# Building the first-window membership masks of the attention phase on the Scalar engine instead of the Vector engine

A Trainium2 kernel in raw Bass, reviewed for correctness before it was run.

## The reference

~~~python
import numpy as np
import jax
import jax.numpy as jnp
def _softmax(x, axis=-1):
    return jax.nn.softmax(x, axis=axis)
def _gelu(x):
    return jax.nn.gelu(x, approximate=True)
def _silu(x):
    return jax.nn.silu(x)
def _sigmoid(x):
    return jax.nn.sigmoid(x)
def _layernorm(x, axis=-1, eps=1e-05):
    m = jnp.mean(x, axis=axis, keepdims=True)
    v = jnp.var(x, axis=axis, keepdims=True)
    return (x - m) / jnp.sqrt(v + eps)
def _scatter_add(tgt, idx, src, axis=0):
    return tgt.at[idx].add(src)
def _segment_sum(src, seg, n):
    return jax.ops.segment_sum(src, seg, n)
kernel_name = 'mk_gnn_ffn_d2_gnn_r8_9b8248'
def setup_inputs(seed: int=0):
    np.random.seed(seed)
    _w = jnp.asarray
    def _rec_inputs():
        import jax
        import jax.numpy as jnp
        _gk = jax.random.key(seed)
        x = -0.0003713 + 1 * jax.random.normal(jax.random.fold_in(_gk, 1), (6250, 256), jnp.float32)
        src = jax.random.randint(jax.random.fold_in(_gk, 2), (100000,), 0, 6250, jnp.int32)
        dst = jnp.minimum((6250 * jax.random.uniform(jax.random.fold_in(_gk, 3), (100000,)) ** 2.0).astype(jnp.int32), 49999)
        _o = jnp.argsort(dst, stable=True)
        src = src[_o]
        dst = dst[_o]
        edge_attr_128 = -5.16925e-05 + 1.00005 * jax.random.normal(jax.random.fold_in(_gk, 11), (100000, 128), jnp.float32)
        return (x, src, dst, edge_attr_128)
    x, src, dst, edge_attr_128 = _rec_inputs()
    def _L0_gnn_setup():
        import jax, jax.numpy as jnp
        import numpy as np
        N_NODES = 6250
        N_EDGES = 200000
        H_SIZE = 256
        HEADS = 8
        HEAD_DIM = H_SIZE // HEADS
        NEG_SLOPE = 0.2
        key = jax.random.key(seed)
        k_x, k_e, k_w, k_as, k_ad, k_b = jax.random.split(key, 6)
        x = jax.random.normal(k_x, (N_NODES, H_SIZE), dtype=jnp.float32)
        edge_index = jax.random.randint(k_e, (2, N_EDGES), 0, N_NODES, dtype=jnp.int64)
        scale = 1.0 / np.sqrt(H_SIZE)
        W = jax.random.normal(k_w, (H_SIZE, HEADS, HEAD_DIM), dtype=jnp.float32) * scale
        att_src = jax.random.normal(k_as, (HEADS, HEAD_DIM), dtype=jnp.float32) * scale
        att_dst = jax.random.normal(k_ad, (HEADS, HEAD_DIM), dtype=jnp.float32) * scale
        bias = jnp.zeros((H_SIZE,), dtype=jnp.float32)
        return {'x': x, 'edge_index': edge_index, 'W': W, 'att_src': att_src, 'att_dst': att_dst, 'bias': bias}
    _L0_gnn_all = _L0_gnn_setup()
    _L0_gnn_in = {k: v for k, v in _L0_gnn_all.items() if k in ('W', 'att_src', 'att_dst', 'bias')}
    del _L0_gnn_all
    def _L0_ffn_setup():
        import jax, jax.numpy as jnp
        import numpy as np
        E = 8
        K = 2
        D = 256
        H = 512
        DOUT = 256
        EPS = 1e-05
        key = jax.random.key(seed)
        ks = jax.random.split(key, 9)
        s = 0.02
        return {'x': jax.random.normal(ks[0], (4, 1024, D), jnp.float32), 'gamma': 1.0 + 0.05 * jax.random.normal(ks[1], (D,), jnp.float32), 'beta': 0.05 * jax.random.normal(ks[2], (D,), jnp.float32), 'Wr': 0.01 * jax.random.normal(ks[3], (D, E), jnp.float32), 'br': jnp.zeros((E,), jnp.float32), 'W1': s * jax.random.normal(ks[4], (E, D, H), jnp.float32), 'b1': s * jax.random.normal(ks[5], (E, H), jnp.float32), 'W2': s * jax.random.normal(ks[6], (E, H, DOUT), jnp.float32), 'b2': s * jax.random.normal(ks[7], (E, DOUT), jnp.float32)}
    _L0_ffn_all = _L0_ffn_setup()
    _L0_ffn_in = {k: v for k, v in _L0_ffn_all.items() if k in ('gamma', 'beta', 'Wr', 'br', 'W1', 'b1', 'W2', 'b2')}
    del _L0_ffn_all
    def _L1_gnn_setup():
        import jax, jax.numpy as jnp
        import numpy as np
        N_NODES = 6250
        N_EDGES = 100000
        IN_DIM = 256
        OUT_DIM = 256
        EDGE_DIM = 128
        BN_EPS = 1e-05
        key = jax.random.key(seed)
        ks = jax.random.split(key, 10)
        s = lambda d: 1.0 / np.sqrt(d)
        return {'x': jax.random.normal(ks[0], (N_NODES, IN_DIM), dtype=jnp.float32), 'edge_index': jax.random.randint(ks[1], (2, N_EDGES), 0, N_NODES, dtype=jnp.int64), 'edge_attr': jax.random.normal(ks[2], (N_EDGES, EDGE_DIM), dtype=jnp.float32), 'W_edge': jax.random.uniform(ks[3], (EDGE_DIM, IN_DIM), jnp.float32, -s(EDGE_DIM), s(EDGE_DIM)), 'b_edge': jnp.zeros((IN_DIM,), jnp.float32), 'W1': jax.random.uniform(ks[4], (IN_DIM, OUT_DIM), jnp.float32, -s(IN_DIM), s(IN_DIM)), 'b1': jnp.zeros((OUT_DIM,), jnp.float32), 'W2': jax.random.uniform(ks[5], (OUT_DIM, OUT_DIM), jnp.float32, -s(OUT_DIM), s(OUT_DIM)), 'b2': jnp.zeros((OUT_DIM,), jnp.float32), 'eps': jnp.float32(0.0), 'gamma': jnp.ones((OUT_DIM,), jnp.float32), 'beta': jnp.zeros((OUT_DIM,), jnp.float32)}
    _L1_gnn_all = _L1_gnn_setup()
    _L1_gnn_in = {k: v for k, v in _L1_gnn_all.items() if k in ('W_edge', 'b_edge', 'W1', 'b1', 'W2', 'b2', 'eps', 'gamma', 'beta')}
    del _L1_gnn_all
    def _L1_ffn_setup():
        import jax, jax.numpy as jnp
        import numpy as np
        E, D, H, TOP_K = (6, 256, 256, 2)
        ROUTER_H = D // 2
        key = jax.random.key(seed)
        ks = jax.random.split(key, 12)
        s = 1.0 / np.sqrt(D)
        sh = 1.0 / np.sqrt(H)
        sr = 1.0 / np.sqrt(ROUTER_H)
        return {'features': jax.random.normal(ks[0], (8, 512, D), dtype=jnp.float32), 'router_w1': jax.random.uniform(ks[1], (D, ROUTER_H), jnp.float32, -s, s), 'router_b1': jnp.zeros((ROUTER_H,), jnp.float32), 'router_w2': jax.random.uniform(ks[2], (ROUTER_H, E), jnp.float32, -sr, sr), 'router_b2': jnp.zeros((E,), jnp.float32), 'expert_w1': jax.random.uniform(ks[3], (E, D, H), jnp.float32, -s, s), 'expert_b1': jnp.zeros((E, H), jnp.float32), 'expert_w2': jax.random.uniform(ks[4], (E, H, H), jnp.float32, -sh, sh), 'expert_b2': jnp.zeros((E, H), jnp.float32), 'expert_w3': jax.random.uniform(ks[5], (E, H, D), jnp.float32, -sh, sh), 'expert_b3': jnp.zeros((E, D), jnp.float32)}
    _L1_ffn_all = _L1_ffn_setup()
    _L1_ffn_in = {k: v for k, v in _L1_ffn_all.items() if k in ('router_w1', 'router_b1', 'router_w2', 'router_b2', 'expert_w1', 'expert_b1', 'expert_w2', 'expert_b2', 'expert_w3', 'expert_b3')}
    del _L1_ffn_all
    return {'x': x, 'src': src, 'dst': dst, 'edge_attr_128': edge_attr_128, 'L0_gnn_W': _L0_gnn_in['W'], 'L0_gnn_att_src': _L0_gnn_in['att_src'], 'L0_gnn_att_dst': _L0_gnn_in['att_dst'], 'L0_gnn_bias': _L0_gnn_in['bias'], 'L0_ffn_gamma': _L0_ffn_in['gamma'], 'L0_ffn_beta': _L0_ffn_in['beta'], 'L0_ffn_Wr': _L0_ffn_in['Wr'], 'L0_ffn_br': _L0_ffn_in['br'], 'L0_ffn_W1': _L0_ffn_in['W1'], 'L0_ffn_b1': _L0_ffn_in['b1'], 'L0_ffn_W2': _L0_ffn_in['W2'], 'L0_ffn_b2': _L0_ffn_in['b2'], 'L1_gnn_W_edge': _L1_gnn_in['W_edge'], 'L1_gnn_b_edge': _L1_gnn_in['b_edge'], 'L1_gnn_W1': _L1_gnn_in['W1'], 'L1_gnn_b1': _L1_gnn_in['b1'], 'L1_gnn_W2': _L1_gnn_in['W2'], 'L1_gnn_b2': _L1_gnn_in['b2'], 'L1_gnn_eps': _L1_gnn_in['eps'], 'L1_gnn_gamma': _L1_gnn_in['gamma'], 'L1_gnn_beta': _L1_gnn_in['beta'], 'L1_ffn_router_w1': _L1_ffn_in['router_w1'], 'L1_ffn_router_b1': _L1_ffn_in['router_b1'], 'L1_ffn_router_w2': _L1_ffn_in['router_w2'], 'L1_ffn_router_b2': _L1_ffn_in['router_b2'], 'L1_ffn_expert_w1': _L1_ffn_in['expert_w1'], 'L1_ffn_expert_b1': _L1_ffn_in['expert_b1'], 'L1_ffn_expert_w2': _L1_ffn_in['expert_w2'], 'L1_ffn_expert_b2': _L1_ffn_in['expert_b2'], 'L1_ffn_expert_w3': _L1_ffn_in['expert_w3'], 'L1_ffn_expert_b3': _L1_ffn_in['expert_b3']}
def reference(x, src, dst, edge_attr_128, L0_gnn_W, L0_gnn_att_src, L0_gnn_att_dst, L0_gnn_bias, L0_ffn_gamma, L0_ffn_beta, L0_ffn_Wr, L0_ffn_br, L0_ffn_W1, L0_ffn_b1, L0_ffn_W2, L0_ffn_b2, L1_gnn_W_edge, L1_gnn_b_edge, L1_gnn_W1, L1_gnn_b1, L1_gnn_W2, L1_gnn_b2, L1_gnn_eps, L1_gnn_gamma, L1_gnn_beta, L1_ffn_router_w1, L1_ffn_router_b1, L1_ffn_router_w2, L1_ffn_router_b2, L1_ffn_expert_w1, L1_ffn_expert_b1, L1_ffn_expert_w2, L1_ffn_expert_b2, L1_ffn_expert_w3, L1_ffn_expert_b3):
    import jax
    import jax.numpy as jnp
    def _L0_gnn_ref(x, edge_index, W, att_src, att_dst, bias):
        import jax, jax.numpy as jnp
        import numpy as np
        N_NODES = 6250
        N_EDGES = 200000
        H_SIZE = 256
        HEADS = 8
        HEAD_DIM = H_SIZE // HEADS
        NEG_SLOPE = 0.2
        N = x.shape[0]
        h = jnp.einsum('nf,fhd->nhd', x, W)
        a_src = jnp.sum(h * att_src, axis=-1)
        a_dst = jnp.sum(h * att_dst, axis=-1)
        src = edge_index[0]
        dst = edge_index[1]
        e = jax.nn.leaky_relu(a_src[src] + a_dst[dst], NEG_SLOPE)
        e_max = jax.ops.segment_max(e, dst, num_segments=N)
        e_exp = jnp.exp(e - e_max[dst])
        denom = jax.ops.segment_sum(e_exp, dst, num_segments=N)
        alpha = e_exp / (denom[dst] + 1e-16)
        msg = h[src] * alpha[:, :, None]
        out = jax.ops.segment_sum(msg, dst, num_segments=N)
        out = out.reshape(N, -1) + bias
        return jax.nn.relu(out)
    def _L0_ffn_ref(x, gamma, beta, Wr, br, W1, b1, W2, b2):
        import jax, jax.numpy as jnp
        import numpy as np
        E = 8
        K = 2
        D = 256
        H = 512
        DOUT = 256
        EPS = 1e-05
        mu = jnp.mean(x, axis=-1, keepdims=True)
        var = jnp.mean(jnp.square(x - mu), axis=-1, keepdims=True)
        xn = (x - mu) * jax.lax.rsqrt(var + EPS) * gamma + beta
        logits = jnp.einsum('bsd,de->bse', xn, Wr) + br
        top_vals, top_idx = jax.lax.top_k(logits, K)
        w = jax.nn.softmax(top_vals, axis=-1)
        w_full = jnp.einsum('bsk,bske->bse', w, jax.nn.one_hot(top_idx, E, dtype=w.dtype))
        y = jnp.zeros(x.shape[:-1] + (DOUT,), x.dtype)
        for e in range(E):
            h = jax.nn.gelu(jnp.einsum('bsd,dh->bsh', xn, W1[e]) + b1[e], approximate=False)
            y_e = jnp.einsum('bsh,hd->bsd', h, W2[e]) + b2[e]
            y = y + y_e * w_full[..., e, None]
        return y
    def _L1_gnn_ref(x, edge_index, edge_attr, W_edge, b_edge, W1, b1, W2, b2, eps, gamma, beta):
        import jax, jax.numpy as jnp
        import numpy as np
        N_NODES = 6250
        N_EDGES = 100000
        IN_DIM = 256
        OUT_DIM = 256
        EDGE_DIM = 128
        BN_EPS = 1e-05
        src, dst = (edge_index[0], edge_index[1])
        e = edge_attr @ W_edge + b_edge
        msg = jax.nn.relu(x[src] + e)
        agg = jax.ops.segment_sum(msg, dst, num_segments=x.shape[0])
        h = (1.0 + eps) * x + agg
        h = jax.nn.relu(h @ W1 + b1) @ W2 + b2
        mean = jnp.mean(h, axis=0)
        var = jnp.var(h, axis=0)
        h = (h - mean) * jax.lax.rsqrt(var + BN_EPS) * gamma + beta
        return jax.nn.relu(h)
    def _L1_ffn_ref(features, router_w1, router_b1, router_w2, router_b2, expert_w1, expert_b1, expert_w2, expert_b2, expert_w3, expert_b3):
        import jax, jax.numpy as jnp
        import numpy as np
        E, D, H, TOP_K = (6, 256, 256, 2)
        ROUTER_H = D // 2
        rh = jax.nn.relu(features @ router_w1 + router_b1)
        expert_logits = jax.nn.softmax(rh @ router_w2 + router_b2, axis=-1)
        top_w, top_i = jax.lax.top_k(expert_logits, TOP_K)
        routing_weights = jax.nn.softmax(top_w, axis=-1)
        h1 = jax.nn.relu(jnp.einsum('bsd,edh->bseh', features, expert_w1) + expert_b1)
        h2 = jax.nn.relu(jnp.einsum('bseh,ehf->bsef', h1, expert_w2) + expert_b2)
        expert_out = jnp.einsum('bsef,efo->bseo', h2, expert_w3) + expert_b3
        sel = jnp.take_along_axis(expert_out, top_i[:, :, :, None], axis=2)
        combined = jnp.sum(sel * routing_weights[..., None], axis=2)
        return combined
    edge_index = jnp.stack([src, dst])
    x = x + _L0_gnn_ref(_layernorm(x, axis=-1), edge_index, L0_gnn_W, L0_gnn_att_src, L0_gnn_att_dst, L0_gnn_bias)
    x = x + _L0_ffn_ref(_layernorm(x, axis=-1)[None], L0_ffn_gamma, L0_ffn_beta, L0_ffn_Wr, L0_ffn_br, L0_ffn_W1, L0_ffn_b1, L0_ffn_W2, L0_ffn_b2)[0]
    x = x + _L1_gnn_ref(_layernorm(x, axis=-1), edge_index, edge_attr_128, L1_gnn_W_edge, L1_gnn_b_edge, L1_gnn_W1, L1_gnn_b1, L1_gnn_W2, L1_gnn_b2, L1_gnn_eps, L1_gnn_gamma, L1_gnn_beta)
    x = x + _L1_ffn_ref(_layernorm(x, axis=-1)[None], L1_ffn_router_w1, L1_ffn_router_b1, L1_ffn_router_w2, L1_ffn_router_b2, L1_ffn_expert_w1, L1_ffn_expert_b1, L1_ffn_expert_w2, L1_ffn_expert_b2, L1_ffn_expert_w3, L1_ffn_expert_b3)[0]
    return x
_drawn_inputs = setup_inputs
def setup_inputs(seed=0):
    import zlib
    import numpy as np
    out = dict(_drawn_inputs(seed))
    spreads = {'L0_gnn_bias': (0.0, 0.1),
     'L0_ffn_br': (0.0, 0.1),
     'L1_gnn_b_edge': (0.0, 0.1),
     'L1_gnn_b1': (0.0, 0.691),
     'L1_gnn_b2': (0.0, 0.8),
     'L1_gnn_gamma': (1.0, 0.2),
     'L1_gnn_beta': (0.0, 0.1),
     'L1_ffn_router_b1': (0.0, 0.1),
     'L1_ffn_router_b2': (0.0, 0.1),
     'L1_ffn_expert_b1': (0.0, 0.8),
     'L1_ffn_expert_b2': (0.0, 0.377),
     'L1_ffn_expert_b3': (0.0, 0.1)}
    factors = {'L0_gnn_att_dst': 2.929,
     'L0_ffn_gamma': 5.658,
     'L0_ffn_beta': 4.869,
     'L0_ffn_b1': 8.0,
     'L0_ffn_b2': 3.366}
    for name, (base, spread) in spreads.items():
        noise = np.random.default_rng([zlib.crc32(name.encode()), seed]).standard_normal(out[name].shape)
        drawn = base * np.exp(spread * noise) if base else spread * noise
        out[name] = jnp.asarray(drawn.astype(out[name].dtype))
    for name, factor in factors.items():
        out[name] = (out[name] * factor).astype(out[name].dtype)
    return out
~~~

## The kernel before

This version passed the check below.

Parts that the change does not touch are left out, as marked.

~~~python
import concourse.bass as bass
from concourse import mybir
from contextlib import ExitStack
fp32 = mybir.dt.float32
bf16 = mybir.dt.bfloat16
i32 = mybir.dt.int32
i16 = mybir.dt.int16
u32 = mybir.dt.uint32
ALU = mybir.AluOpType
ACT = mybir.ActivationFunctionType
AX = mybir.AxisListType
P = 128
N = 6250
D = 256
KD = D // P
E = 100000
HEADS = 8
HD = D // HEADS
NEG_SLOPE = 0.2
ED = 128
EPS = 1e-5
BIG = 1e30
NT = -(-N // P)
FULL_T = N // P
TAIL = N - FULL_T * P
CB = 8
EB = CB * P
NB = -(-E // EB)
NCH = NB * CB
LAST_E = E - (NB - 1) * EB
CQ = -(-NCH // P)
LAST_ROWS = NCH - (CQ - 1) * P
COUNT_AT, FURTHER_AT = 6, 12
BODIES_FIELD = 255
FIELD, FURTHER_FIELD = 63, (1 << 14) - 1
HC = CB // 2
BQ = P // CB
GT = 4
NG = NT // GT
GN = GT * P
ET = 2
EN = ET * P
PARTS = 3
EN_BITS = EN.bit_length() - 1
RT = 7
NR = NT // RT
NA = NT + 1
XW = D + 2
REGION = NT * P + GN
HW = HD + 1
MSG = HEADS * HW
SC = 2 * CB
NS = NCH // SC
SLOTS = 4
PT = PARTS * 2 * HEADS
VW = P + HEADS
AHEAD = 10
class Mem:
    pass
def new_semaphore(nc, mem, ctx, name):
    s = ctx.enter_context(nc.semaphore(name))
    mem.used.append(s)
    return s
def gather_semaphore(nc, mem, name):
    return mem.top.enter_context(nc.semaphore(name))
# ... lines 66 to 90 left out
def phase_front(nc, mem, a):
    WN = MSG + HEADS
    XB, HB_ = 2, 2
    with ExitStack() as ctx:
        sb = lambda n, s, d=fp32: ctx.enter_context(nc.sbuf_tensor(f"fr_{n}", s, d))
        pb = lambda n, s: ctx.enter_context(nc.psum_tensor(f"fr_{n}", s, fp32))
        sem = lambda n: new_semaphore(nc, mem, ctx, f"fr_{n}")
# ... lines 98 to 122 left out
        W = sb("W", [P, KD, WN])
# ... lines 124 to 149 left out
        HALVES = ((0, GT), (GT, RT - GT))
# ... lines 151 to 153 left out
        QUADS = [(of, q, min(4, CQ - q)) for of in range(2) for q in range(0, CQ, 4)]
# ... lines 155 to 225 left out
        def _(dve):
# ... lines 227 to 262 left out
            v.memset(raw_next[:, :, :], -1).then_inc(filled, 1)
            v.memset(mem.ones[:, :], 1.0).then_inc(zeroed, 1)
            v.memset(mem.zeros[:, :], 0.0).then_inc(zeroed, 1)
            v.memset(mem.X[:, FULL_T, :], 0.0).then_inc(zeroed, 1)
# ... lines 267 to 373 left out
            v.tensor_tensor(mem.node_of[:, :], turn_f[:, 0:NB], base_f[:, 0:NB], ALU.add).then_inc(windowed, 1)
            v.tensor_tensor(mem.key_e[:, :], rel_i[:, :], dst_i[:, :], ALU.add).then_inc(windowed, 1)
            dve.wait_ge(step, 10)
            v.tensor_scalar(plus_one[:, :], counts[:, :], 1.0, None, ALU.add).then_inc(step, 1)
# ... lines 378 to 446 left out
        def _(act):
# ... lines 448 to 471 left out
            def scaled(n, j):
                t = n * RT + j
                nc.scalar.activation(xs[:, n % XB, j, :], mem.X[:, t, :], ACT.Identity,
                                     bias=minus[:, t:t + 1], scale=mem.rstd[:, t:t + 1]).then_inc(xs_ready, 1)
            def turned(n, h, u, t0, nt):
                act.wait_ge(tr_done, u + 1)
# ... lines 478 to 505 left out
def tile_at(tensor, t, w=None):
# ... lines 507 to 509 left out
    return ap.rearrange("p a f -> p (a f)")
def col(tensor, t):
    return tensor[:, t:t + 1] if isinstance(t, int) else tensor[:, bass.ds(t, 1)]
def tile_of(first, r):
# ... lines 514 to 530 left out
def phase_node_scores(nc, mem, msg, landed):
    with ExitStack() as ctx:
        sb = lambda n, s, d=fp32: ctx.enter_context(nc.sbuf_tensor(f"ns_{n}", s, d))
        sem = lambda n: new_semaphore(nc, mem, ctx, f"ns_{n}")
# ... lines 535 to 545 left out
        ps = ctx.enter_context(nc.psum_tensor("ns_ps", [P, 2 * 512], fp32))
        ps_e = ctx.enter_context(nc.psum_tensor("ns_pse", [P, 512], fp32))
        ps_n = ctx.enter_context(nc.psum_tensor("ns_psn", [P, 512], fp32))
# ... lines 549 to 553 left out
        STEPS = 5
# ... lines 555 to 572 left out
        def _(dve):
# ... lines 574 to 576 left out
            def body(b):
                for j in range(CB):
# ... lines 579 to 584 left out
                    with dve.Fori(0, NT) as t:
                        q = c * NT + t
                        dve.wait_ge(ends_taken, 2 * c + 2)
                        nc.vector.tensor_scalar(inside[:, :], end_rows[:, 0, :], col(mem.node_id, t), None,
                                                ALU.is_equal).then_inc(inside_ready, 1)
                        dve.wait_ge(found, q + 1)
# ... lines 591 to 596 left out
                    with dve.Fori(0, NT) as t:
                        q = c * NT + t
                        dve.wait_ge(taken, c + 1)
                        nc.vector.tensor_scalar(inside[:, :], end_rows[:, 1, :], col(mem.node_id, t), None,
                                                ALU.is_equal).then_inc(step, 1)
                        dve.wait_ge(step, q * STEPS + 1)
# ... lines 603 to 638 left out
                        nc.tensor.matmul(ps_n[:, 0:HEADS], inside[:, :], tile_at(mem.a_node, t)[:, 0:HEADS],
                                         start=True, stop=True).then_inc(found, 1)
                    pe.wait_ge(spread_ready, c + 1)
                    for h in range(HEADS):
                        ins = nc.tensor.matmul(ps[:, h * P:(h + 1) * P], spread[:, h, :], mem.ident[:, :], start=True, stop=True)
                    ins.then_inc(turned, 1)
            general(pe, body)
def phase_attention(nc, mem, acc, msg, landed):
    LEAD = 3
    with ExitStack() as ctx:
        sb = lambda n, s, d=fp32: ctx.enter_context(nc.sbuf_tensor(f"at_{n}", s, d))
        sem = lambda n: new_semaphore(nc, mem, ctx, f"at_{n}")
        member = [sb(f"member{k}", [P, CB, P]) for k in range(3)]
        first_t = sb("first_t", [P, 2, EB], bf16)
        more_t = sb("more_t", [P, EB], bf16)
        dst_row = sb("dst_row", [P, 2, EB], i16)
        zeros = sb("zeros", [P, P], bf16)
        first_parts = sb("first_parts", [P, 2, 2, PT], bf16)
        more_parts = sb("more_parts", [P, 2, PT], bf16)
        resets = sb("resets", [P, 2, 2, P])
        chain_reset = sb("chain_reset", [1, 2, 2 * P])
        of_dst = sb("of_dst", [P, 2, SC, 2 * HEADS])
        score, shift, above = sb("score", [P, HEADS, SC]), sb("shift", [P, HEADS, SC]), sb("above", [P, HEADS, SC])
        run_f, run_b, run_to, run_max = (sb(n, [P, P]) for n in ("run_f", "run_b", "run_to", "run_max"))
        carry_row, carry_col = sb("carry_row", [1, 2, HEADS, SC]), sb("carry_col", [P, 2])
        bound = sb("bound", [1, 2, HEADS])
        early, fall, scale, scale_1 = (sb(n, [1, HEADS]) for n in ("early", "fall", "scale", "scale_1"))
        ps_a = ctx.enter_context(nc.psum_tensor("at_ps", [P, 3, 512], fp32))
        ps_s = ctx.enter_context(nc.psum_tensor("at_pss", [P, 2, 512], fp32))
        ps_t = ctx.enter_context(nc.psum_tensor("at_pst", [P, 512], fp32))
        ps_c = ctx.enter_context(nc.psum_tensor("at_psc", [P, 512], fp32))
        ps_r = ctx.enter_context(nc.psum_tensor("at_psr", [P, 512], fp32))
        made, taken = sem("made"), sem("taken")
        first_marked, first_spread = sem("first_marked"), sem("first_spread")
        more_marked, more_spread = sem("more_marked"), sem("more_spread")
        first_cut, more_cut = sem("first_cut"), sem("more_cut")
        scored, turned, scanned, crossed = sem("scored"), sem("turned"), sem("scanned"), sem("crossed")
        chained, carried, carry_in, turned_back = sem("chained"), sem("carried"), sem("carry_in"), sem("turned_back")
        shifted, weighted, msg_done = sem("shifted"), sem("weighted"), sem("msg_done")
        scale_in, scale_ready, scale_spread, rescaled = sem("scale_in"), sem("scale_ready"), sem("scale_spread"), sem("rescaled")
        first_ready, first_summed, first_out = sem("first_ready"), sem("first_summed"), sem("first_out")
        more_ready, more_summed, more_out = sem("more_ready"), sem("more_summed"), sem("more_out")
        slot_read = sem("slot_read")
        reset_in = [sem(f"reset_in{s}") for s in range(2)]
        chain_in = [sem(f"chain_in{s}") for s in range(2)]
        dst_in = [sem(f"dst_in{s}") for s in range(2)]
        CHAINED = 6
        turn = ps_t[:, 0:P]
        turn_back = ps_t[:, P:2 * P]
        cross = [ps_c[0:1, w * VW:w * VW + P] for w in range(2)]
        edge_of = [ps_c[0:1, w * VW + P:(w + 1) * VW] for w in range(2)]
        block = ctx.enter_context(nc.Block(no_gpsimd_drain=True))
        def heads_first(tile, h0):
            return tile[:, :, h0:h0 + HEADS].rearrange("p c h -> p h c")
        def weight_col(s):
            return msg[:, s, :, :].rearrange("p c (h w) -> p h c w", w=HW)[:, :, :, HD]
        def steps(eng, do):
            rounds = (NS - LEAD - 1) // SLOTS
            with eng.Fori(0, rounds) as i:
                for s in range(SLOTS):
# ... lines 699 to 701 left out
        def later(n, k, s, i):
            return k + n, (s + n) % SLOTS, i + (s + n) // SLOTS
        def has(n, k):
            return not isinstance(k, int) or k + n < NS
        def use_of(s, i):
            return 2 * i + s // 2 + 1
# ... lines 708 to 732 left out
        def _(dve):
            dve.sem_inc(more_spread, 1)
            dve.sem_inc(first_summed, 2)
            dve.sem_inc(first_out, 2)
            dve.sem_inc(more_out, 1)
            nc.vector.memset(zeros[:, :], 0.0).then_inc(made, 1)
            nc.vector.memset(bound[:, :, :], -BIG).then_inc(made, 1)
            dve.wait_ge(made, 2)
            def mark(dst, b, r):
                return nc.vector.scalar_tensor_tensor(dst[:, :, :], mem.iota_row[:, :].unsqueeze(1).to_broadcast([P, CB, P]),
                                                      col(mem.neg_base, r),
                                                      cols(mem.key_e, b * CB, CB).unsqueeze(2).to_broadcast([P, CB, P]),
                                                      op0=ALU.subtract, op1=ALU.is_equal)
            def mark_t(k, p):
                dve.wait_ge(dst_in[p], 16 * k + 16)
                if not isinstance(k, int) or k > 0:
                    dve.wait_ge(first_spread, 2 * k + (p - 1))
                nc.vector.tensor_scalar(first_t[:, p, :], dst_row[:, p, :], col(mem.node_of, 2 * k + p), None,
                                        ALU.is_equal).then_inc(first_marked, 1)
            def mark_more_t(k, p, pair):
                _, count, further = pair
                with dve.If(count > 1):
                    with dve.Fori(1, count) as r:
                        dve.wait_ge(more_spread, further + r)
                        nc.vector.tensor_scalar(more_t[:, :], dst_row[:, p, :], col(mem.neg_base, r), col(mem.node_of, 2 * k + p),
                                                ALU.add, ALU.is_equal).then_inc(more_marked, 1)
            def take_spread(k, s):
# ... lines 760 to 764 left out
            def scores(k, s, i):
                dve.wait_ge(landed[s], 16 * SC * (i + 1))
                dve.wait_ge(taken, k + 1)
                if not isinstance(k, int) or k > 0:
                    dve.wait_ge(shifted, 2 * k)
                nc.vector.tensor_tensor(score[:, :, :], weight_col(s), heads_first(of_dst[:, s % 2, :, :], 0), ALU.add)\
# ... lines 771 to 787 left out
            def flag(k, w):
                return mem.flags[0:1, k, w:w + 1] if isinstance(k, int) else \
                    mem.flags[0:1, bass.ds(k, 1), w:w + 1].rearrange("o k w -> o (k w)")
            def carry_over(k, s, i):
# ... lines 792 to 801 left out
                dve.wait_ge(carry_in, k + 1)
                nc.vector.tensor_tensor_scan(run_to[:, :], resets[:, s % 2, 0, :], turn, carry_col[:, 0:1],
                                             ALU.add, ALU.max).then_inc(scanned, 1)
                dve.wait_ge(scanned, 4 * k + 3)
                nc.vector.tensor_tensor_scan(run_max[:, ::-1], resets[:, s % 2, 1, ::-1], run_to[:, ::-1], carry_col[:, 1:2],
                                             ALU.add, ALU.max).then_inc(scanned, 1)
            def shift_scores(k, s, i):
                dve.wait_ge(turned_back, k + 1)
                nc.vector.tensor_tensor(above[:, :, :], turn_back.rearrange("p (h c) -> p h c", c=SC),
                                        heads_first(of_dst[:, s % 2, :, :], HEADS), ALU.max).then_inc(shifted, 1)
                dve.wait_ge(shifted, 2 * k + 1)
                nc.vector.tensor_tensor(shift[:, :, :], score[:, :, :], above[:, :, :], ALU.subtract).then_inc(shifted, 1)
            def scale_less_one(k):
                dve.wait_ge(scale_in, k + 1)
                nc.vector.tensor_scalar(scale_1[:, :], scale[:, :], 1.0, None, ALU.subtract).then_inc(scale_ready, 1)
            def mark_first(k, p):
                b = 2 * k + p
                dve.wait_ge(first_summed, b + 1)
                mark(member[p], b, 0).then_inc(first_ready, 1)
            def add_rows(bank, k, p, t):
                b = 2 * k + p
                nc.vector.scalar_tensor_tensor(tile_at(acc, t), ps_a[:, bank, 0:MSG], col(mem.in_first, b), tile_at(acc, t),
                                               op0=ALU.mult, op1=ALU.add)
                after = (t + 1).with_bounds(min_val=0, max_val=NA - 1)
                return nc.vector.scalar_tensor_tensor(tile_at(acc, after), ps_a[:, bank, 0:MSG], col(mem.in_next, b),
                                                      tile_at(acc, after), op0=ALU.mult, op1=ALU.add)
            def add_first(k, p, pairs):
                dve.wait_ge(first_out, 2 * k + p + 2)
                dve.wait_ge(first_summed, 2 * k + p + 3)
                if p == 0:
                    dve.wait_ge(rescaled, k + 1)
                add_rows(p, k, p, pairs[0]).then_inc(first_out, 1)
            def weigh(k, s, quarter):
                dve.wait_ge(weighted, k + 1)
# ... lines 836 to 846 left out
            def further_windows(k, p, pairs):
                first, count, further = pairs
                with dve.If(count > 1):
                    with dve.Fori(1, count) as r:
                        dve.wait_ge(first_out, 2 * k + 4)
                        dve.wait_ge(more_out, further + r)
                        mark(member[2], 2 * k + p, r).then_inc(more_ready, 1)
                        dve.wait_ge(more_summed, further + r)
                        add_rows(2, k, p, tile_of(first, r)).then_inc(more_out, 1)
# ... lines 856 to 865 left out
                dve.wait_ge(more_spread, further + count)
                take_spread(k, k)
            scores(0, 0, 0)
            mark_step(2)
            scan_chunks(0, 0, 0)
            scan_step(0, 0, 0)
            carry_over(0, 0, 0)
            scan_edges(0, 0, 0)
            shift_scores(0, 0, 0)
            scale_less_one(0)
            def body(k, s, i):
                nxt = later(1, k, s, i)
                pairs = two_pairs(nc, dve, mem, 2 * k)
                if has(1, k):
                    scores(*nxt)
                mark_first(k, 0)
                weigh(k, s, 0)
                if has(1, k):
                    scan_chunks(*nxt)
                if has(2, k):
                    take_spread(k + 2, (s + 2) % SLOTS)
                mark_first(k, 1)
                weigh(k, s, 1)
                if has(LEAD, k):
                    ahead = two_pairs(nc, dve, mem, 2 * k + 2 * LEAD)
                    mark_t(k + LEAD, 0)
                if has(1, k):
                    scan_step(*nxt)
                    carry_over(*nxt)
                rescale(k, pairs[0])
                weigh(k, s, 2)
                if has(1, k):
                    scan_edges(*nxt)
                weigh(k, s, 3)
                if has(LEAD, k):
                    mark_t(k + LEAD, 1)
                if has(1, k):
                    shift_scores(*nxt)
                    scale_less_one(k + 1)
# ... lines 905 to 907 left out
                further_windows(k, 1, pairs[1])
                if has(LEAD, k):
                    mark_more_t(k + LEAD, 0, ahead[0])
                    mark_more_t(k + LEAD, 1, ahead[1])
            steps(dve, body)
        @block.tensor
        def _(pe):
            pe.wait_ge(made, 2)
            def spread_scores(k, pairs, free=None):
                pe.wait_ge(taken, k)
                if free is not None:
                    nc.tensor.matmul(ps_s[:, 0, 0:HEADS], zeros[:, :], zeros[:, 0:HEADS],
                                     start=True, stop=True, skip_group_check=True).then_inc(free, 1)
# ... lines 921 to 943 left out
            def cross_chunks(k):
# ... lines 945 to 947 left out
                heads = ps_c[0:1, 0:2 * VW].rearrange("p (w v) -> p w v", v=VW)[:, :, 0:P]\
                    .rearrange("p w (h c) -> p w h c", c=SC)[:, :, :, 0]
                nc.tensor.matmul(heads, mem.ones[0:1, 0:1], bound[:, :, :], start=False, stop=True, skip_group_check=True)\
                    .then_inc(crossed, 1)
            def carry_columns(k):
# ... lines 953 to 960 left out
            def spread_scale(k):
                pe.wait_ge(scale_ready, k + 1)
                pe.wait_ge(first_ready, 2 * k + 1)
                nc.tensor.matmul(ps_r[:, 0:HEADS], member[0][0:1, 0, :], scale_1[:, :], start=True, stop=True).then_inc(scale_spread, 1)
            def products(which, k, s, p, half):
                for j in range(half * HC, (half + 1) * HC):
                    c = p * CB + j
                    ins = nc.tensor.matmul(ps_a[:, which, 0:MSG], member[which][:, j, :], msg[:, s, c, :], start=(j == 0), stop=(j == CB - 1))
                return ins
            def first_half(k, s, p, half):
                if half == 0:
                    pe.wait_ge(first_ready, 2 * k + p + 1)
                    pe.wait_ge(first_out, 2 * k + p + 1)
                pe.wait_ge(msg_done, 4 * k + 2 * p + half + 1)
                ins = products(p, k, s, p, half)
                if half == 1:
                    ins.then_inc(first_summed, 1)
            def further_windows(k, s, p, pairs):
                _, count, further = pairs
# ... lines 980 to 991 left out
            def body(k, s, i):
                if has(1, k):
                    turn_scores(k + 1)
                spread_scale(k)
                first_half(k, s, 0, 0)
                pairs = two_pairs(nc, pe, mem, 2 * k)
                if has(1, k):
                    cross_chunks(k + 1)
                first_half(k, s, 0, 1)
                if has(1, k):
                    carry_columns(k + 1)
                if has(LEAD, k):
                    ahead = two_pairs(nc, pe, mem, 2 * k + 2 * LEAD)
                first_half(k, s, 1, 0)
                if has(1, k):
                    turn_max(k + 1)
                first_half(k, s, 1, 1)
                further_windows(k, s, 0, pairs[0])
                further_windows(k, s, 1, pairs[1])
                if has(LEAD, k):
                    spread_scores(k + LEAD, ahead, slot_read)
            steps(pe, body)
        @block.scalar
        def _(act):
            def cut(out, tile, k, p):
                b = 2 * k + p
                nc.scalar.activation(out[:, 0, :], tile_at(mem.parts, tile), ACT.Copy, scale=col(mem.in_first, b))
                return nc.scalar.activation(out[:, 1, :], tile_at(mem.parts, (tile + 1).with_bounds(min_val=0, max_val=NA - 1)),
                                            ACT.Copy, scale=col(mem.in_next, b))
            def cut_first(k, pairs):
                for p in range(2):
                    if not isinstance(k, int) or k > 0:
                        act.wait_ge(first_spread, 2 * k + (p - 1))
                    cut(first_parts[:, p, :, :], pairs[p][0], k, p).then_inc(first_cut, 1)
            def cut_further(k, pairs):
                for p in range(2):
                    first, count, further = pairs[p]
                    with act.If(count > 1):
                        with act.Fori(1, count) as r:
                            act.wait_ge(more_spread, further + r)
                            cut(more_parts, tile_of(first, r), k, p).then_inc(more_cut, 1)
            def take_carry(k):
                act.wait_ge(carried, k + 1)
                nc.scalar.activation(carry_col[:, :], ps_t[:, 2 * P:2 * P + 2], ACT.Copy).then_inc(carry_in, 1)
            def scale_of(k):
                act.wait_ge(chained, CHAINED * k + 5)
                nc.scalar.activation(scale[:, :], fall[:, :], ACT.Exp).then_inc(scale_in, 1)
            def weights(k, s):
                act.wait_ge(shifted, 2 * k + 2)
                nc.scalar.activation(weight_col(s), shift[:, :, :], ACT.Exp).then_inc(weighted, 1)
            for k in range(LEAD):
                pairs = two_pairs(nc, act, mem, 2 * k)
                cut_first(k, pairs)
                cut_further(k, pairs)
            take_carry(0)
            scale_of(0)
            weights(0, 0)
            def body(k, s, i):
                if has(LEAD, k):
                    ahead = two_pairs(nc, act, mem, 2 * k + 2 * LEAD)
                if has(1, k):
                    take_carry(k + 1)
                    scale_of(k + 1)
                if has(LEAD, k):
                    cut_first(k + LEAD, ahead)
                if has(1, k):
                    weights(k + 1, (s + 1) % SLOTS)
                if has(LEAD, k):
                    cut_further(k + LEAD, ahead)
            steps(act, body)
class Moe:
    pass
def phase_route(nc, mem, a, m, src):
    NE, BUFS = m.experts, 3
    with ExitStack() as ctx:
        sb = lambda n, s, d=fp32: ctx.enter_context(nc.sbuf_tensor(f"{m.name}r_{n}", s, d))
        pb = lambda n, s: ctx.enter_context(nc.psum_tensor(f"{m.name}r_{n}", s, fp32))
        sem = lambda n: new_semaphore(nc, mem, ctx, f"{m.name}r_{n}")
        xs = sb("xs", [P, BUFS, RT, XW])
        xT = sb("xT", [P, 2, KD, GN])
        wr = sb("wr", [P, m.router_blocks, NE])
        br = sb("br", [P, NE])
        if m.router_hidden:
# ... lines 1075 to 1092 left out
        var_ready, rooted, normed = sem("var_ready"), sem("rooted"), sem("normed")
        if m.attention is not None:
            heads = m.attention[:, :, :].rearrange("p t (h w) -> p t h w", w=HW)
            den, bias, part_x = sb("den", [P, NT, HEADS]), sb("bias", [P, D]), sb("part_x", [P, RT, D])
            x_in = [sem(f"x_in{n}") for n in range(NR)]
            tail_zero, tail_in, bias_in, heads_read = sem("tail_zero"), sem("tail_in"), sem("bias_in"), sem("heads_read")
# ... lines 1099 to 1111 left out
        sent = [gather_semaphore(nc, mem, f"{m.name}r_sent{s}") for s in range(BUFS)]
        block = ctx.enter_context(nc.Block(no_gpsimd_drain=True))
        HALVES = ((0, GT), (GT, RT - GT))
        halves = [(n, h, 2 * n + h, t0, nt) for n in range(NR) for h, (t0, nt) in enumerate(HALVES)]
        def y_groups(n):
            if m.attention is not None or n >= NR:
                return range(0)
            return range(-(-n * RT // GT), -(-(n + 1) * RT // GT))
# ... lines 1120 to 1126 left out
        def _(sp):
# ... lines 1128 to 1134 left out
            if m.attention is not None:
                sp.dma_start(bias[:, :], a["L0_gnn_bias"].partition_broadcast(P)).then_inc(bias_in, 16)
                load_x(0)
            sp.dma_start(br[:, :], a[m.router_bias].partition_broadcast(P)).then_inc(w_in, 16)
# ... lines 1139 to 1197 left out
        def _(dve):
# ... lines 1199 to 1212 left out
            def denominators(tiles):
                chain(v.tensor_scalar(den[:, tiles, :], heads[:, tiles, :, HD], 1e-16, None, ALU.add))
                chain(v.reciprocal(den[:, tiles, :], den[:, tiles, :]))
            def scale(n):
                tiles = slice(n * RT, (n + 1) * RT)
                chain(v.tensor_tensor(part_x[:, :, :].rearrange("p t (h d) -> p t h d", d=HD), heads[:, tiles, :, 0:HD],
# ... lines 1219 to 1442 left out
        def _(act):
# ... lines 1444 to 1446 left out
            def normalize(n):
# ... lines 1448 to 1451 left out
                for j in range(RT):
                    t = n * RT + j
                    nc.scalar.activation(xs[:, s, j, 0:D], mem.X[:, t, :], ACT.Identity,
                                         bias=minus[:, t:t + 1], scale=mem.rstd[:, t:t + 1]).then_inc(xs_ready, 1)
            def take_y(n):
                for g in y_groups(n):
# ... lines 1458 to 1467 left out
            def take_hidden(n, h, u, t0, nt):
                act.wait_ge(rh_done, u + 1)
                nc.scalar.activation(rh[:, u % 2, 0:nt * P], ps_rh[:, 0:nt * P], ACT.Relu, bias=br1[:, 0:1]).then_inc(rh_ready, 1)
            def take_biases():
                act.wait_ge(b_turned, 1)
# ... lines 1473 to 1513 left out
def phase_experts(nc, mem, a, m):
    NE, LAYERS = m.experts, len(m.weights)
    HB, hiddens = m.HB, m.hiddens
    HPG = hiddens * HB
    with ExitStack() as ctx:
        sb = lambda n, s, d=fp32: ctx.enter_context(nc.sbuf_tensor(f"{m.name}e_{n}", s, d))
        pb = lambda n, s: ctx.enter_context(nc.psum_tensor(f"{m.name}e_{n}", s, fp32))
        sem = lambda n: new_semaphore(nc, mem, ctx, f"{m.name}e_{n}")
        W = m.W + [sb(f"w{l}", [P, NE, KD if l == 0 else HB, D if l == hiddens else m.hidden]) for l in range(m.early, LAYERS)]
        B = m.B
# ... lines 1524 to 1536 left out
        sent = gather_semaphore(nc, mem, m.name + "e_sent")
        hid_done, act_done, y_done, y_ready, y_free = sem("hid_done"), sem("act_done"), sem("y_done"), sem("y_ready"), sem("y_free")
        block = ctx.enter_context(nc.Block(no_gpsimd_drain=True))
        TOP = 2 * NT * P // EN + NE
# ... lines 1541 to 1626 left out
        def _(act):
# ... lines 1628 to 1633 left out
            def turned(g):
                act.wait_ge(tr_done, g + 1)
                feature_major(nc, m, xT, ps_t, EN).then_inc(xt_ready, 1)
                act.wait_ge(dest_ready, g if isinstance(g, int) and g > 0 else (g if not isinstance(g, int) else 1))
                of = whose[:, g & 1, :, :] if isinstance(g, int) else \
                    whose[:, bass.ds(g & 1, 1), :, :].rearrange("p a t w -> p (a t) w")
                nc.scalar.copy(of, xs[:, :, D:XW]).then_inc(whose_in, 1)
            turned(0)
            def group(e, r, g):
                for l in range(hiddens):
                    for b in range(HB):
                        act.wait_ge(hid_done, g * HPG + (l * HB + b + 1))
                        nc.scalar.activation(hT[l][:, b, :], ps_h[:, (l * HB + b) % 2, 0:EN], m.act,
                                             bias=B[l][:, e, b:b + 1]).then_inc(act_done, 1)
                    if l == 0:
                        turned(g + 1)
            groups(act, group)
def phase_combine(nc, mem, m, out=None):
    TC, BUFS = 7, 3
    SIZES = (3, 7, 7, 7, 7, 7, 5, 4, 2)
    BLOCKS = [(sum(SIZES[:n]), nt) for n, nt in enumerate(SIZES)]
    STEPS = len(BLOCKS)
    with ExitStack() as ctx:
        sb = lambda n, s, d=fp32: ctx.enter_context(nc.sbuf_tensor(f"{m.name}c_{n}", s, d))
        sem = lambda n: new_semaphore(nc, mem, ctx, f"{m.name}c_{n}")
# ... lines 1659 to 1699 left out
def phase_combine_norm(nc, mem, m, xn, bias_ap, table):
    BUFS = 3
    SIZES = (2, 5, 7, 7, 7, 7, 7, 4, 3)
    BLOCKS = [(sum(SIZES[:n]), nt) for n, nt in enumerate(SIZES)]
    STEPS = len(BLOCKS)
    with ExitStack() as ctx:
        sb = lambda n, s: ctx.enter_context(nc.sbuf_tensor(f"cn_{n}", s, fp32))
        sem = lambda n: new_semaphore(nc, mem, ctx, f"cn_{n}")
# ... lines 1708 to 1719 left out
        def _(sp):
# ... lines 1721 to 1732 left out
            load(0)
            sp.dma_start(bias[:, :], bias_ap.partition_broadcast(P)).then_inc(bias_in, 16)
            for n in range(1, BUFS):
                load(n)
# ... lines 1737 to 1742 left out
        def _(dve):
# ... lines 1744 to 1776 left out
            def add_bias(n):
                dve.wait_ge(scaled, n + 1)
                v.tensor_tensor(xn[:, tiles_of(n), 0:D], xn[:, tiles_of(n), 0:D],
                                bias[:, :].unsqueeze(1).to_broadcast([P, BLOCKS[n][1], D]), ALU.add).then_inc(biased, 1)
            for n in range(STEPS):
                combine(n)
# ... lines 1783 to 1813 left out
def sparse_moe(nc, mem, a, m, src, out=None):
    with ExitStack() as ctx:
        sb = lambda n, s, d=fp32: ctx.enter_context(nc.sbuf_tensor(f"{m.name}_{n}", s, d))
# ... lines 1817 to 1837 left out
def phase_edge_messages(nc, mem, a, acc):
    RING = 4
    with ExitStack() as ctx:
        sb = lambda n, s, d=fp32: ctx.enter_context(nc.sbuf_tensor(f"em_{n}", s, d))
        pb = lambda n, s: ctx.enter_context(nc.psum_tensor(f"em_{n}", s, fp32))
        sem = lambda n: new_semaphore(nc, mem, ctx, f"em_{n}")
# ... lines 1844 to 1856 left out
        landed = [gather_semaphore(nc, mem, "em_landed" + str(s)) for s in range(RING)]
# ... lines 1858 to 1897 left out
        def _(dve):
            dve.sem_inc(acc_done, 1)
            nc.vector.memset(acc[:, :, 0:D], 0.0).then_inc(cleared, 1)
            dve.wait_ge(cleared, 1)
            def mark(dst, b, r):
                return nc.vector.scalar_tensor_tensor(dst[:, :, :], mem.iota_row[:, :].unsqueeze(1).to_broadcast([P, CB, P]),
                                                      col(mem.neg_base, r),
                                                      cols(mem.key_e, b * CB, CB).unsqueeze(2).to_broadcast([P, CB, P]),
                                                      op0=ALU.subtract, op1=ALU.is_equal)
            def mark_first(b, s):
                mark(member[s % 2], b, 0).then_inc(first_ready, 1)
            def add(b, s, i):
                dve.wait_ge(landed[s], 16 * CB * (i + 1))
# ... lines 1911 to 1926 left out
            def body(b, s, i):
                first, count, before, further = body_pairs(dve, mem, b)
                with dve.If(count > 1):
                    with dve.Fori(1, count) as r:
                        dve.wait_ge(summed, before + r + is_further(r))
                        mark(member[2], b, r).then_inc(more_ready, 1)
                        accumulate(before + (r - 1), b, tile_of(first, r - 1), is_further(r).with_bounds(min_val=0, max_val=1))
                if last_plus(1, b):
# ... lines 1935 to 1939 left out
        def _(pe):
# ... lines 1941 to 1975 left out
            def body(b, s, i):
# ... lines 1977 to 1980 left out
                first, count, before, further = body_pairs(pe, mem, b)
                pe.wait_ge(first_ready, b + 1)
                pe.wait_ge(acc_done, before + 1)
                products(0, member[s % 2], s, b).then_inc(summed, 1)
                with pe.If(count > 1):
                    with pe.Fori(1, count) as r:
                        pe.wait_ge(more_ready, further + r)
                        pe.wait_ge(acc_done, before + r + is_further(r))
                        products(1, member[2], s, b).then_inc(summed, 1)
            batches(pe, body)
        @block.scalar
        def _(act):
# ... lines 1993 to 2001 left out
            def body(b, s, i):
                for h in range(2):
                    half = slice(h * HC, (h + 1) * HC)
                    act.wait_ge(add_done, 2 * b + (h + 1))
                    nc.scalar.activation(msg[:, s, half, :], msg[:, s, half, :], ACT.Relu).then_inc(relu_done, 1)
                if last_plus(2, b):
                    take_attr(b + 2, s)
# ... lines 2009 to 2013 left out
def phase_node_hidden(nc, mem, a, acc, scale, shift):
    NQ = NG + 1
    with ExitStack() as ctx:
        sb = lambda n, s, d=fp32: ctx.enter_context(nc.sbuf_tensor(f"ml_{n}", s, d))
        pb = lambda n, s: ctx.enter_context(nc.psum_tensor(f"ml_{n}", s, fp32))
        sem = lambda n: new_semaphore(nc, mem, ctx, f"ml_{n}")
# ... lines 2020 to 2046 left out
        def _(dve):
# ... lines 2048 to 2079 left out
            dve.wait_ge(rooted, 1)
            v.reciprocal(scale[:, :], std[:, :]).then_inc(step, 1)
            dve.wait_ge(step, 5)
            v.tensor_tensor(scale[:, :], scale[:, :], vecs[:, 2, :], ALU.mult).then_inc(step, 1)
            dve.wait_ge(step, 6)
            v.tensor_tensor(shift[:, :], mv[:, :, 0], scale[:, :], ALU.mult).then_inc(step, 1)
            dve.wait_ge(step, 7)
            v.tensor_tensor(shift[:, :], vecs[:, 3, :], shift[:, :], ALU.subtract).then_inc(step, 1)
# ... lines 2088 to 2156 left out
def build(nc, a, out):
# ... lines 2158 to 2160 left out
    with top:
        sb = lambda n, s, d=fp32: top.enter_context(nc.sbuf_tensor(n, s, d))
        mem.x_sorted = nc.dram_tensor("x_sorted", [8 * REGION, XW], fp32, kind="Internal").ap()
        mem.y_table = nc.dram_tensor("y_table", [2 * NT * P + 2 * GN, D], fp32, kind="Internal").ap()
        mem.tick = top.enter_context(nc.semaphore("tick"))
        mem.used, mem.top = [], top
        dr = lambda n, s, d=fp32: nc.dram_tensor(n, s, d, kind="Internal").ap()
# ... lines 2168 to 2189 left out
        with ExitStack() as inner:
            mem.parts = inner.enter_context(nc.sbuf_tensor("parts", [P, NA, PT], bf16))
            early = inner.enter_context(ExitStack())
            mem.a_node = early.enter_context(nc.sbuf_tensor("a_node", [P, NT, 2 * HEADS], fp32))
            phase_front(nc, mem, a)
            msg = mem.room[:, :].rearrange("p (s c f) -> p s c f", s=SLOTS, c=SC)
            landed = [gather_semaphore(nc, mem, "at_landed" + str(s)) for s in range(SLOTS)]
# ... lines 2197 to 2225 left out
_OUTS = [((N, D), "float32")]
def kernel(**inputs):
# ... lines 2228 to 2233 left out
    for name, value in inputs.items():
# ... lines 2235 to 2238 left out
        args[name] = nc.dram_tensor(f"in_{name}_dram", a.shape, _mybir.dt.from_np(a.dtype), kind="ExternalInput").ap()
    outs = [nc.dram_tensor(f"out_{i}_dram", shape, _mybir.dt.from_np(_np.dtype(dtype)), kind="ExternalOutput").ap()
# ... lines 2241 to 2245 left out
~~~

## The change

The attention phase needs, for every batch of edges, a 0/1 mask saying which node of the batch's first window each edge belongs to. The change takes that mask off the busy Vector engine and builds it on the Scalar engine in two passes: `Abs(key - iota)` into a bf16 buffer, then `Relu(1 - distance)` into `member[p]`. The distances for step k+1 are computed early and the mask is finished as soon as the Tensor engine has released the buffer. `cut_first` moves to the head of the Scalar engine's step so that the Tensor engine's spreading work is fed sooner.

~~~diff
--- before.py
+++ after.py
@@ -650,8 +650,9 @@
         sem = lambda n: new_semaphore(nc, mem, ctx, f"at_{n}")
         member = [sb(f"member{k}", [P, CB, P]) for k in range(3)]
         first_t = sb("first_t", [P, 2, EB], bf16)
         more_t = sb("more_t", [P, EB], bf16)
+        apart = [sb(f"apart{p}", [P, CB, P], bf16) for p in range(2)]
         dst_row = sb("dst_row", [P, 2, EB], i16)
         zeros = sb("zeros", [P, P], bf16)
         first_parts = sb("first_parts", [P, 2, 2, PT], bf16)
         more_parts = sb("more_parts", [P, 2, PT], bf16)
@@ -675,8 +676,9 @@
         scored, turned, scanned, crossed = sem("scored"), sem("turned"), sem("scanned"), sem("crossed")
         chained, carried, carry_in, turned_back = sem("chained"), sem("carried"), sem("carry_in"), sem("turned_back")
         shifted, weighted, msg_done = sem("shifted"), sem("weighted"), sem("msg_done")
         scale_in, scale_ready, scale_spread, rescaled = sem("scale_in"), sem("scale_ready"), sem("scale_spread"), sem("rescaled")
+        apart_ready = sem("apart_ready")
         first_ready, first_summed, first_out = sem("first_ready"), sem("first_summed"), sem("first_out")
         more_ready, more_summed, more_out = sem("more_ready"), sem("more_summed"), sem("more_out")
         slot_read = sem("slot_read")
         reset_in = [sem(f"reset_in{s}") for s in range(2)]
@@ -813,12 +815,8 @@
                 nc.vector.tensor_tensor(shift[:, :, :], score[:, :, :], above[:, :, :], ALU.subtract).then_inc(shifted, 1)
             def scale_less_one(k):
                 dve.wait_ge(scale_in, k + 1)
                 nc.vector.tensor_scalar(scale_1[:, :], scale[:, :], 1.0, None, ALU.subtract).then_inc(scale_ready, 1)
-            def mark_first(k, p):
-                b = 2 * k + p
-                dve.wait_ge(first_summed, b + 1)
-                mark(member[p], b, 0).then_inc(first_ready, 1)
             def add_rows(bank, k, p, t):
                 b = 2 * k + p
                 nc.vector.scalar_tensor_tensor(tile_at(acc, t), ps_a[:, bank, 0:MSG], col(mem.in_first, b), tile_at(acc, t),
                                                op0=ALU.mult, op1=ALU.add)
@@ -877,15 +875,13 @@
                 nxt = later(1, k, s, i)
                 pairs = two_pairs(nc, dve, mem, 2 * k)
                 if has(1, k):
                     scores(*nxt)
-                mark_first(k, 0)
                 weigh(k, s, 0)
                 if has(1, k):
                     scan_chunks(*nxt)
                 if has(2, k):
                     take_spread(k + 2, (s + 2) % SLOTS)
-                mark_first(k, 1)
                 weigh(k, s, 1)
                 if has(LEAD, k):
                     ahead = two_pairs(nc, dve, mem, 2 * k + 2 * LEAD)
                     mark_t(k + LEAD, 0)
@@ -1022,8 +1018,22 @@
                 for p in range(2):
                     if not isinstance(k, int) or k > 0:
                         act.wait_ge(first_spread, 2 * k + (p - 1))
                     cut(first_parts[:, p, :, :], pairs[p][0], k, p).then_inc(first_cut, 1)
+            def key_distance(k, p):
+                b = 2 * k + p
+                if not isinstance(k, int) or k > 0:
+                    act.wait_ge(first_ready, b - 1)
+                for j in range(CB):
+                    ins = nc.scalar.activation(apart[p][:, j, :], mem.iota_row[:, :], ACT.Abs,
+                                               bias=col(mem.key_e, b * CB + j), scale=-1.0)
+                ins.then_inc(apart_ready, 1)
+            def mark_first(k, p):
+                b = 2 * k + p
+                act.wait_ge(apart_ready, b + 1)
+                act.wait_ge(first_summed, b + 1)
+                nc.scalar.activation(member[p][:, :, :], apart[p][:, :, :], ACT.Relu, bias=mem.ones[:, 0:1], scale=-1.0)\
+                    .then_inc(first_ready, 1)
             def cut_further(k, pairs):
                 for p in range(2):
                     first, count, further = pairs[p]
                     with act.If(count > 1):
@@ -1042,21 +1052,27 @@
             for k in range(LEAD):
                 pairs = two_pairs(nc, act, mem, 2 * k)
                 cut_first(k, pairs)
                 cut_further(k, pairs)
+            for p in range(2):
+                key_distance(0, p)
+            for p in range(2):
+                mark_first(0, p)
             take_carry(0)
             scale_of(0)
             weights(0, 0)
             def body(k, s, i):
                 if has(LEAD, k):
                     ahead = two_pairs(nc, act, mem, 2 * k + 2 * LEAD)
+                    cut_first(k + LEAD, ahead)
                 if has(1, k):
+                    for p in range(2):
+                        key_distance(k + 1, p)
                     take_carry(k + 1)
                     scale_of(k + 1)
-                if has(LEAD, k):
-                    cut_first(k + LEAD, ahead)
-                if has(1, k):
+                    mark_first(k + 1, 0)
                     weights(k + 1, (s + 1) % SLOTS)
+                    mark_first(k + 1, 1)
                 if has(LEAD, k):
                     cut_further(k + LEAD, ahead)
             steps(act, body)
 class Moe:
~~~

## The check

The check is the build for the chip, then a run in the instruction-level simulator with its race detector on. The run must end, and the outputs must be finite and agree with the reference within bounds. The ways it can end:

A. it passes
B. a data race: two accesses to the same memory (SBUF, PSUM or DRAM) that nothing orders, a PSUM bank conflict among them
C. a semaphore race: a wait that different increments can meet, or an increment or clear that is not ordered with a wait and can change what the wait sees
D. deadlock or hang: instructions wait on each other for ever, whether the build finds the cycle, the simulator stops, or the run times out
E. NaN or inf turns up in an output or on the way
F. wrong values: finite, but they differ from the reference by more than the check allows
G. a read of memory that was never written or still holds another tile's data, or an access out of bounds
H. the build refuses the kernel: no space, an operand or instruction that the hardware rules do not allow, or a check of the builder such as low-precision accumulation
I. the chip stops the program with an error

## The review, before the run

**Numerics.** The old mask was `iota - neg_base[0] == key_e`. `mark_more_t` adds `neg_base[r]` to shift by r windows, so column 0 should be zero. `key_e` is a sum of two integer tensors, so the distance is an integer. In bf16, 0 and 1 are exact and any larger distance, thousands included, rounds to something above 1. `Relu(1 - d)` is then exactly 1 or 0. Negative padding keys give d ≥ 1. The layout matches: column `b * CB + j` fills `[:, j, :]`. The last index is 97·8+7 = 783, with NCH = 784.

**`apart[p]`.** Only the Scalar engine writes and reads it.
- Read after write: the eighth activation increments `apart_ready`, and `mark_first` waits for `b + 1`. One increment covers eight in-order writes, as `cut` already does with two.
- Write after read: `key_distance` waits `first_ready >= b - 1`, which means `mark_first(b - 2)` has finished. Step 0 needs no wait.

**`member[p]`.**
- `mark_first(b)` waits `first_summed >= b + 1`. The Vector engine seeds that semaphore with 2, so batches up to b-2 are summed.
- `spread_scale` also reads `member[0]`, but it precedes those products on the Tensor engine.
- PE still waits `first_ready >= 2k + p + 1`, now fed by one in-order engine.
- The seed of 2 comes before any PE increment, because PE needs `first_ready`, which itself needs the seed.

**Ordering formerly carried by the Vector engine's `first_ready`.** This is the main risk, because a Vector completion used to stand behind that semaphore.
- `ps_r`: `spread_scale(k)` overwrites what `rescale(k-1)` reads. `scale_ready >= k + 1` comes from `scale_less_one(k)`, which follows `rescale(k-1)` in the same Vector body, so the two stay ordered.
- `ps_a`: `first_half` waits on `first_out` explicitly.
- `acc`: `add_first` names no `more_out`. However, `first_summed` depends on `msg_done` from `weigh`, which is issued after the previous step's further windows.
- `rescale(k)` follows `carry_over(k+1)`, which waits on `chained` increments from the current body. Earlier Vector writes to `acc` are therefore complete.
- The Vector engine's dropped wait on `first_summed` had the same value, 2k+p+1, as `add_first(k-1, p)` already waits for.

**Deadlock.**
- In body k, `cut_first(k+3)` waits `first_spread` 2k+5 and 2k+6. These are `spread_scores(k+2)`, at the end of PE body k-1.
- That needs Vector body k-1 and `cut_first(k+2)` from Scalar body k-1, and nothing from Scalar body k. Moving it ahead of `take_carry(k+1)` closes no cycle.
- `mark_first(k+1, 0)` needs batch 2k summed, which needs only `weigh(k, 0..1)` and the earlier carry chain. `weights(k+1)` needs `turn_max(k+1)`, which PE issues after `first_half(k, s, 1, 0)`.
- `mark_first(k+1, 1)` needs batch 2k+1, which needs `weigh(k, 3)`, and that does not wait for `weights(k+1)`.
- In the prologue, `mark_first(0, p)` waits for 1 and 2, both met by the seed.

**Trip counts.** NS = 49. The loop covers 11 rounds of 4 steps, and steps 44 to 48 run unrolled. `has(1, k)` stops at step 48. Each semaphore gets exactly 98 increments. `ahead` is defined under the same condition as its uses.

**Build.**
- The two buffers cost 4 KiB per partition. The attention tensors, `msg` and `acc` look as if they leave room if `mem.X` shares `mem.room`, but those allocations are not shown.
- A dynamic pointer operand on an activation already exists as `scale=col(mem.in_first, b)`.
- `mem.ones` feeds an fp32 matmul, so its dtype fits. Its partition count and the dtype of `key_e` are not shown.
- The Trainium skill's ScalarE page lists Abs and Relu as filler in every table set, beside Exp.

**Least trusted place.** The unseen DMA-issuing code might wait on `first_ready` as a proxy for Vector progress, for example to reuse `dst_row`. The prologue reloads `dst_row` before any `first_ready` exists, so `taken` is the likelier gate.

Chances: A 80%, B 6%, C 2%, D 3%, E 1%, F 2%, G 1%, H 4%, I 1%.

Forecast: A

## The result

The version passed the check. It also gave the right result on a Trainium2 chip.

## Which parts matter

Each of these was run through the same check:

- the change without its part at lines 817 to 881 (from `def mark_first(k, p):`) of the kernel before: failed with a data race ("RaceCondition: Single-core race (core 0) / READ(at_member0) without proper synchronization with prior op WRITE(at_member0) which is DVE instruction #242, but this READ is only synchronized with DVE instructions through #241. / Prior Instruction I-5775 : DVE TensorScalarPtr out=[dt.float32@at_member0_set:[[1024, 128], [1, 1024]]] in=[dt.float32@iota_row_set:[[128, 128], [0, 8], [1, 128]], dt.float32@neg_base_set:[[49, 128], [1, 1]], dt.float32@key_e_set:R[DVE_tmp_5780][[784, 128], [1, 8], [0, 128]]] op0=AluOpType.subtract reverse0=False op1=AluOpType.is_e")

## Why

**One producer for `first_ready`.** This is the place a run decides. The PE reads `member[p]` after `pe.wait_ge(first_ready, 2 * k + p + 1)` in `first_half`, and reads `member[0]` after `pe.wait_ge(first_ready, 2 * k + 1)` in `spread_scale`. Those counts assume one increment per batch, in batch order. The Scalar engine's `mark_first` gives that: batch b makes increment b + 1.

With that part of the removal on the Vector side left out, both engines wrote `member[0]` and both incremented `first_ready`. The count then rose by two for each batch that uses `member[0]`, so a PE wait could be met before the Vector write had finished. The detector reported `READ(at_member0) without proper synchronization with prior op WRITE(at_member0) which is DVE instruction #242`. The printed text does not name the reading engine; in the printed code the readers of `member[0]` are the two PE functions above. Keeping the Vector calls beside the Scalar ones is therefore wrong.

**Reuse of `member[p]`.** `act.wait_ge(first_summed, b + 1)` guards the overwrite. The Vector engine seeds the semaphore with `dve.sem_inc(first_summed, 2)`, so b + 1 means b - 1 PE increments, which covers batches 0 to b - 2. The last user of that buffer is batch b - 2. `spread_scale` reads `member[0]` earlier in PE order than those products. A wait of b would let the mask be overwritten while the PE still multiplies by it (not run).

The seed and the PE both feed this semaphore. The Scalar engine's first waits, for 1 and 2, cannot be met by the PE instead, because the PE needs `first_ready` first, and its first increment comes after the wait for 1. The seed meets that wait and adds 2 at once, so the wait for 2 is met as well.

**Reuse of `apart[p]`.** `act.wait_ge(apart_ready, b + 1)` puts the eight distance writes before the `Relu` pass. `act.wait_ge(first_ready, b - 1)` puts that pass for batch b - 2 before the next distances. Both are waits of one engine on itself, and both counts match. Dropping either would leave a dependency inside one engine to program order alone (not run).

**Order that once passed through the Vector mask.**
- `spread_scale(k)` overwrites `ps_r`. It waits for `scale_ready` from `scale_less_one(k)`, which stands after `rescale(k - 1)` in the Vector body of step k - 1.
- The accumulator banks have their own `first_out` waits.
- The dropped Vector wait was for 2k + p + 1. `add_first(k - 1, p)` already waits for 2(k - 1) + p + 3, the same number.

**The moved `cut_first`.** At the head of Scalar body k it waits for `first_spread` 2k + 5 and 2k + 6. The PE supplies these through `spread_scores(k + 2)` at the end of PE body k - 1. That needs `cut_first(k + 2)`, at the head of Scalar body k - 1, which comes before the waiter. Nothing it needs in the printed code comes from Scalar body k, and the run ended, so no cycle closes.

**Numerics.** An integer distance of 0 or 1 is exact in bf16, and a larger one does not round below 1. `Relu` with scale -1 and bias 1 then gives exactly 1 or 0. A fractional key would have given a fractional mask. The tool message shows `key_e` as `dt.float32` with rows of 784, enough for the largest column, 783.

**Not settled.** That `neg_base` column 0 is zero, that `mem.ones` has enough partitions, and that the two new buffers fit are not shown by the printed code; the pass and the chip run support them. Only one left-out part was run. No run isolates the new waits or the moved `cut_first`.

## On a chip

A simulator pass leaves open whether the chip's table-driven `Abs` and `Relu` give exact integers and an exact 0 or 1, and whether the active table set holds them. This rests on the Trainium skill's "ScalarE: Activation LUTs", which gives both a 1 ULP budget, lists them as filler in every set, and says a function missing from the set writes wrong results without a fault. That budget is a stop criterion for generating the tables and does not by itself promise exact values; the Trainium2 run gave the right result.

## The review in hindsight

The forecast was right. The deciding step was "PE still waits `first_ready >= 2k + p + 1`, now fed by one in-order engine". The run that kept the Vector version shows that this single source is what the order rests on.

The review also asked which orderings had silently passed through the old Vector increment. It took up `ps_r`, `ps_a`, `acc` and the dropped `first_summed` wait one by one, with matching numbers for the last. Its argument for `rescale(k)` does not reach step 48, where `has(1, k)` is false and `carry_over(k + 1)` is not called; the printed code does not show what orders `rescale` there.

Some closures were softer. That column 0 of `neg_base` is zero was inferred from `mark_more_t`. The space for the two buffers was judged by appearance, not summed. That padding keys are negative was taken for granted. The pass supports the result but does not prove each step. The 4% on H and the named doubt about unseen waits on `first_ready` fitted what could be read.

## What to carry to other kernels

When a producer moves from one engine to another, make sure the old producer and all its calls are gone. If both still increment one semaphore and the consumer's count is left unchanged, that count no longer shows that both writes have finished; here the race detector reported it. Then list what else the old engine's increment used to order, and find another wait for each item. A dependency that now lies inside the Scalar or Vector engine needs a semaphore wait or an explicit drain that covers it: the Trainium skill's VectorE page reports stale same-engine reads with no semaphore between.
